# A change to a kernel

A Trainium2 kernel in raw Bass. Each change is traced through the code before it is run; then its result is given, and at the end why.

## The inputs

From the reference program:

~~~python
kernel_name = 'mk_decoder_preln_d1_seqx_r4_79a0c9'
~~~

The reference program's inputs, by name, type and shape:

~~~text
x: float32 [4, 512, 512]
itok_BxS_13_99985: int32 [4, 512]
ctx_2048: float32 [4, 512, 512]
L0_attn_w_gate: float32 [2816, 512]
L0_attn_g_gate: float32 [512]
L0_attn_w_down: float32 [512, 1408]
L0_attn_g_down: float32 [1408]
L0_ffn_gate_w: float32 [8, 512]
L0_ffn_w_gate: float32 [8, 512, 352]
L0_ffn_w_up: float32 [8, 512, 352]
L0_ffn_w_down: float32 [8, 352, 512]
L0_ffn_sw_gate: float32 [512, 704]
L0_ffn_sw_up: float32 [512, 704]
L0_ffn_sw_down: float32 [704, 512]
~~~

## The kernel

This version passes the check below. Parts that the changes do not touch are left out, as marked.

~~~python
from collections import namedtuple
from contextlib import ExitStack
import numpy as np
import concourse.bass as bass
import concourse.mybir as mybir
F32, F16, BF16 = mybir.dt.float32, mybir.dt.float16, mybir.dt.bfloat16
I32 = mybir.dt.int32
ALU = mybir.AluOpType
ACT = mybir.ActivationFunctionType
AX = mybir.AxisListType
P = 128
D = 512
KD = D // P
N = 2048
T = N // P
IA = 1408
KI = IA // P
CW = 352
HALVES = 2
CA = IA // CW
E_B, E_C = 4, 8
J_B = T + E_B - 1
J_C = 2 * T + E_C - 1
VOCAB = 25000
PER_EXPERT = VOCAB // E_B
IC = 352
ICP = 384
IS = 704
SHARES = IS // IC
SLOT = KD * 2 * IC + (ICP // P) * D
LOADS_PER_SLOT = 4
CHUNK = SLOT // LOADS_PER_SLOT
SLOTS = SHARES + E_C
CHUNKS = SLOTS * LOADS_PER_SLOT
assert SHARES == 2 and CHUNK * LOADS_PER_SLOT == SLOT
EPS_LN, EPS_RMS, EPS_Q = 1e-5, 1e-6, 1e-5
MAGIC = 12582912.0
SCALE_B, SCALE_C = 256.0, 64.0
R0 = 24
R1 = R0 + J_C
TILES = SHARES * T + J_C
S_ROUNDS = T - 1
PAIRS = T // 2
SELS = 8
Step = namedtuple("Step", "t u h first")
def pipeline(engine, count, stages, begin=None, end=None, kind=None):
    todo = [(g, stage, *(span[0] if span else (0, count))) for g, stage, *span in stages]
# ... lines 48 to 54 stand in the diff
            for g, stage, lo, hi in todo:
                if lo <= r - g < hi:
                    stage(Step(r - g, (r - g) % 2, (r - g) // 2, r - g))
    if turns == 0:
        straight(range(begin, end))
        return
    straight(range(begin, first))
    with engine.Fori(0, turns) as i:
        for c in range(2):
            for g, stage, _, _ in todo:
                t = first + c - g
                stage(Step(i * 2 + t, t % 2, i + t // 2, t))
    straight(range(first + 2 * turns, end))
# ... lines 68 to 76 stand in the diff
    if s.first < R0:
        return s.h + 1
    return s.h - ((R1 + (R1 + s.u) % 2) // 2 - R0 // 2 - 1)
def output_pair(s):
    k = s.first - (TILES - PAIRS)
    return s.t - (TILES - PAIRS), k % 2, s.h + (k // 2 - s.first // 2)
def before(engine, sem, t, back, per=1):
    if isinstance(t, int) and t < back:
        return
    engine.wait_ge(sem, (t - (back - 1)) * per)
def build(nc, x, tok, wgate, wdown, ggate, gdown, ctxt, gatew, wmoe, out):
    ctx = ExitStack()
    with ctx:
        def sb(name, shape, dt):
            return ctx.enter_context(nc.sbuf_tensor(name, shape, dt))
        def sem(name):
            return ctx.enter_context(nc.semaphore(name))
        def two(name):
            return [sem(f"{name}{i}") for i in range(2)]
        def dram(name, shape, dt):
            return nc.dram_tensor(name, shape, dt, kind="Internal").ap()
        x1_d, x2_d = (dram(n, (N, D), F32) for n in ("x1_d", "x2_d"))
# ... lines 99 to 105 stand in the diff
            def __init__(self, tensor, slot, slots):
                self.flat, self.at, self.end = tensor, slot * SLOT, (slot + slots) * SLOT
            def take(self, n, dt):
                words = n * (2 if dt == F32 else 1)
                view = self.flat[:, self.at:self.at + words]
                self.at += words
                assert self.at <= self.end
                return view if dt == F16 else view.bitcast(dt)
        stage_hi, stage_lo = Carver(w_hi, 0, 4), Carver(w_lo, 0, 4)
        OG = 2 * IA
        wg32 = [stage_hi.take(OG, F32) for _ in range(3)] + [stage_lo.take(OG, F32)]
        wd32 = stage_lo.take(KI * D, F32)
        tern_hi, tern_lo = Carver(w_hi, 4, 2), Carver(w_lo, 4, 2)
        wgT = [tern_hi.take(OG, BF16) for _ in range(3)] + [tern_lo.take(OG, BF16)]
        wdT = tern_lo.take(KI * D, BF16)
        a6h, a6l, a9h, a9l = Carver(w_hi, 6, 1), Carver(w_lo, 6, 1), Carver(w_hi, 9, 1), Carver(w_lo, 9, 1)
        xin = [a6h.take(D, F32) for _ in range(2)]
        xcen = [a6h.take(D, F32) for _ in range(2)]
        xq = [a6l.take(D, BF16) for _ in range(2)]
        xqT = [a6l.take(D, BF16) for _ in range(2)]
        xmag = [a6l.take(D, F32) for _ in range(2)]
        gg = a9h.take(D, F32)
        hA = a9l.take(D, F32)
        ah, al = Carver(w_hi, 0, 4), Carver(w_lo, 0, 4)
        sw = [ah.take(IA, F32) for _ in range(2)]
        swg = [ah.take(IA, F32) for _ in range(2)]
        sil = [ah.take(CW, F32) for _ in range(2)]
        gd = ah.take(IA, F32)
        squares = ah.take(IA, BF16)
        qd = [al.take(IA, BF16) for _ in range(2)]
        qdT = [al.take(IA, BF16) for _ in range(2)]
        xres = [al.take(D, F32) for _ in range(2)]
        x1 = [al.take(D, F32) for _ in range(2)]
        c_hi, c_lo = Carver(w_hi, 7, 2).take(E_B * KD * D, F16), Carver(w_lo, 7, 2).take(E_B * KD * D, F16)
        b9h = Carver(w_hi, 9, 1)
        bs = [b9h.take(D, F32) for _ in range(2)]
        bpT = [b9h.take(2 * D, F16).rearrange("p (a n) -> p a n", a=2) for _ in range(2)]
        s9h, s9l = Carver(w_hi, 9, 1), Carver(w_lo, 9, 1)
        hS = s9h.take(D, F32)
        xS = [s9h.take(D, F32) for _ in range(2)]
# ... lines 146 to 155 stand in the diff
        yrow = [sb(f"yrow{i}", [P, D], F32) for i in range(2)]
        cs = sb("cs", [P, ICP], F32)
        cpT = sb("cpT", [P, 2, ICP], F16)
        eyeF, eyeH, eyeB = sb("eyeF", [P, P], F32), sb("eyeH", [P, P], F16), sb("eyeB", [P, P], BF16)
        onesF = sb("onesF", [P, P], F32)
        onesH, triH = sb("onesH", [P, P], F16), sb("triH", [P, P], F16)
# ... lines 162 to 165 left out
        asum = sb("asum", [P, KD + 2], F32)
# ... lines 167 to 170 left out
        gw32 = sb("gw32", [P, KD * E_C], F32)
        gw_hi, gw_lo = sb("gw_hi", [P, KD * E_C], F16), sb("gw_lo", [P, KD * E_C], F16)
# ... lines 173 to 189 left out
        oh12 = [sb(f"oh{c}_", [P, T, E_C], F32) for c in range(2)]
# ... lines 191 to 211 left out
        wtop = [sb(f"wtop{c}", [P, T], F32) for c in range(2)]
        banks = ctx.enter_context(nc.psum_tensor("banks", [P, 8, 512], F32))
        def bank(b, n=512, at=0):
            return banks[:, b, at:at + n]
# ... lines 216 to 221 left out
        wg_in = [sem(f"wg_in{k}") for k in range(KD)]
# ... lines 223 to 246 left out
        b_hi, b_lo, b_y, b_yev, b_out = sem("b_hi"), sem("b_lo"), sem("b_y"), sem("b_yev"), two("b_out")
        s_x, s_idx, s_y = two("s_x"), sem("s_idx"), two("s_y")
        s_x2, s_st, s_mo, s_rs, s_small = sem("s_x2"), sem("s_st"), sem("s_mo"), sem("s_rs"), sem("s_small")
        s_h, s_hi, s_lo, s_x2out, s_hout = sem("s_h"), sem("s_hi"), sem("s_lo"), two("s_x2out"), two("s_hout")
        s_T, s_ev, s_lg, s_lgev = sem("s_T"), sem("s_ev"), sem("s_lg"), sem("s_lgev")
        pad_done = sem("pad_done")
        exp_done = sem("exp_done")
# ... lines 254 to 259 stand in the diff
        def tiles(ap, t):
            return ap[bass.ds(t * P, P), :]
        def alone(engine, name, s, value):
            engine.wait_ge(s, value)
            engine.sem_inc(passed[name], 1)
        def slot_9_free(engine):
            engine.wait_ge(s_lg, T)
            engine.wait_ge(s_hi, T)
            engine.wait_ge(s_lo, T)
# ... lines 269 to 274 stand in the diff
        @block.sync
        def _(sp):
            sp.dma_start(tokI[:], tok[:]).then_inc(tok_in, 16)
            sp.dma_start(gg, ggate.broadcast_to([P, D])).then_inc(gains_in, 16)
            sp.dma_start(gw32[:], gatew[:]).then_inc(gains_in, 16)
            for k in range(KD):
                sp.dma_start(wg32[k], wgate[:, k * OG:(k + 1) * OG]).then_inc(wg_in[k], 16)
                if k < 2:
                    sp.dma_start(xin[k], tiles(x, k)).then_inc(x_in[k], 16)
            sp.dma_start(wd32, wdown[:]).then_inc(wd_in, 16)
            def load_x(s):
                if isinstance(s.t, int) and s.t < 2:
# ... lines 287 to 289 left out
                sp.dma_start(xin[s.u], tiles(x, s.t)).then_inc(x_in[s.u], 16)
            def load_res(s):
                if isinstance(s.t, int) and s.t == 0:
                    sp.wait_ge(tern_done, KD + 2)
                before(sp, x1_done, s.t, 2)
                sp.dma_start(xres[s.u], tiles(x, s.t)).then_inc(xr_in[s.u], 16)
            def load_ctx(s):
                before(sp, ctx_lo, s.t, 2)
                sp.dma_start(wstage[s.u][:, 0:D], ctxt[:, bass.ds(s.t * D, D)]).then_inc(ctx_in[s.u], 16)
            def store_x1(s):
                sp.wait_ge(x1_done, s.t + 1)
                sp.dma_start(tiles(x1_d, s.t), x1[s.u]).then_inc(x1_out[s.u], 16)
            def store_hb(s):
                sp.wait_ge(hi_done, s.t + 1)
                sp.wait_ge(lo_done, s.t + 1)
                sp.dma_start(tiles(hB_d, s.t), rows[s.u][:]).then_inc(hb_out[s.u], 16)
            stages = [(3, store_x1), (1, load_res), (0, load_ctx), (3, store_hb), (-5, load_x)]
            pipeline(sp, T, stages, end=-2)
            sp.wait_ge(tern_done, KD)
            sp.dma_start(gd, gdown.broadcast_to([P, IA])).then_inc(gd_in, 16)
            pipeline(sp, T, stages, begin=-2)
            def load_w(q, u, wait):
                if wait:
                    sp.wait_ge(wlo_done, q - 1)
                sp.dma_start(wstage[u][:], wmoe[bass.ds(q * P, P), :]).then_inc(w_in[u], 16)
            def b_load(s):
                if isinstance(s.t, int) and s.t < 2:
                    sp.wait_ge(ctx_lo, T)
                load_w(s.t, s.u, not (isinstance(s.t, int) and s.t < 2))
            def b_store(s):
                sp.wait_ge(b_yev, s.t + 1)
                sp.dma_start(tiles(yB_d, s.t), yrow[s.u][:]).then_inc(b_out[s.u], 16)
            pipeline(sp, J_B, [(-1, b_load), (1, b_store)])
            def s_load(s):
                before(sp, s_x2out[s.u], s.h, 1, 16)
                before(sp, s_h, s.t, 2)
                sp.dma_start(xS[s.u], tiles(x1_d, s.t)).then_inc(s_x[s.u], 16)
            def s_storex2(s):
                sp.wait_ge(s_x2, s.t + 1)
                sp.dma_start(tiles(x2_d, s.t), xS[s.u]).then_inc(s_x2out[s.u], 16)
            def s_storeh(s):
                sp.wait_ge(s_hi, s.t + 1)
                sp.wait_ge(s_lo, s.t + 1)
# ... lines 333 to 338 stand in the diff
                if isinstance(s.t, int) and s.t < 2:
# ... lines 340 to 379 stand in the diff
        def _(pool):
            for m in (eyeF, onesF):
                pool.memset(m[:], 0.0 if m is eyeF else 1.0).then_inc(const_steps, 1)
            pool.memset(triH[:], 1.0).then_inc(const_steps, 1)
            pool.memset(onesH[:], 1.0).then_inc(consts, 1)
            pool.memset(powh[:], -0.5).then_inc(consts, 1)
# ... lines 386 to 393 left out
            def rsqrt_chain(done, n0, src, eps, tmp, dst, last):
                pool.tensor_scalar(tmp, src, eps, None, ALU.add).then_inc(done, 1)
                alone(pool, "pool", done, n0 + 1)
                pool.tensor_tensor(dst, tmp, powh[:], ALU.pow).then_inc(last, 1)
            def small_x(s):
                w, n0 = smA[s.u], s.t * 3
                alone(pool, "pool", x_mom, s.t + 1)
# ... lines 401 to 403 left out
                pool.tensor_scalar(w[:, 0:1], mv[s.u][:, 1:2], 1.0 + EPS_RMS, EPS_RMS * EPS_LN, ALU.mult, ALU.add).then_inc(smA_s, 1)
                alone(pool, "pool", smA_s, n0 + 1)
                pool.tensor_tensor(w[:, 1:2], w[:, 0:1], powh[:], ALU.pow).then_inc(smA_s, 1)
                alone(pool, "pool", smA_s, n0 + 2)
                alone(pool, "pool", x_max, s.t + 1)
                pool.tensor_scalar(w[:, 2:3], xmax[s.u][:], w[:, 1:2], EPS_Q, ALU.mult, ALU.max).then_inc(smA_s, 1)
            def gains(s, half):
                at = slice(half * IA // HALVES, (half + 1) * IA // HALVES)
                alone(pool, "pool", sw_done, s.t * CA + (half + 1) * CA // HALVES)
                before(pool, d_q, s.t, 2)
                pool.sem_inc(passed["pool"], 1)
                if isinstance(s.t, int) and s.t == 0:
                    pool.wait_ge(gd_in, 16)
                pool.tensor_tensor(swg[s.u][:, at], sw[s.u][:, at], gd[:, at], ALU.mult).then_inc(swg_done, 1)
            def small_g(s):
                w, n0 = smG[s.u], s.t * 3
                alone(pool, "pool", sq_done, s.t + 1)
                alone(pool, "pool", g_max, s.t + 1)
# ... lines 422 to 424 left out
                pool.tensor_scalar(w[:, 0:1], ssq[s.u][:], 1.0 / IA, EPS_RMS, ALU.mult, ALU.add).then_inc(smG_s, 1)
# ... lines 426 to 428 left out
                pool.tensor_scalar(w[:, 2:3], gmax[s.u][:], w[:, 1:2], EPS_Q, ALU.mult, ALU.max).then_inc(smG_s, 1)
            def small_b(s):
                alone(pool, "pool", mo1, s.t + 1)
                rsqrt_chain(smB_s, s.t, mv1[:, 1:2], EPS_LN, var1[:], rstd1[:], rs1)
            def h_lo(s):
                alone(pool, "pool", hi_done, s.t + 1)
# ... lines 435 to 437 left out
            pipeline(pool, T, [(-2, small_x), (1, small_g), (3, small_b), (0, lambda s: gains(s, 0)),
                               (0, lambda s: gains(s, 1)), (3, h_lo)])
            def gather(s, order, done, index, inv, dst, table, t0=0):
                pool.tensor_copy(index[s.u][:], inv[:, bass.ds(s.t - t0, 1)]).then_inc(order, 1)
                alone(pool, "pool", order, s.t + (1 - t0))
                pool.indirect_dma_start(out=dst[s.u][:] if dst is rows else dst[s.u], out_offset=None, in_=table[:, :],
                                        in_offset=bass.IndirectOffsetOnAxis(ap=index[s.u][:], axis=0)).then_inc(done[s.u], 16)
# ... lines 445 to 447 left out
            def b_gather(s):
                if not (isinstance(s.t, int) and s.t < 2):
                    alone(pool, "pool", b_T, s.t - 1)
                    alone(pool, "pool", b_rows[s.u], s.h * 16)
                gather(s, b_idx, b_rows, idx, invB, rows, hB_d)
            pipeline(pool, J_B, [(-1, b_gather)])
            for u in range(2):
                pool.wait_ge(b_out[u], 16 * ((J_B + 1 - u) // 2))
                pool.wait_ge(b_rows[u], 16 * ((J_B + 1 - u) // 2))
            def s_gather(s):
                if not (isinstance(s.t, int) and s.t < 2):
                    alone(pool, "pool", s_x2, s.t - 1)
                    alone(pool, "pool", s_y[s.u], s.h * 16)
                gather(s, s_idx, s_y, idx, posB, yS, yB_d)
            def s_rstd(s):
                alone(pool, "pool", s_mo, s.t + 1)
                rsqrt_chain(s_small, s.t, mv1[:, 1:2], EPS_LN, var1[:], rstd1[:], s_rs)
            pipeline(pool, T, [(-4, s_gather), (-3, s_rstd)])
            for u in range(2):
                pool.wait_ge(s_hout[u], 16 * HALF)
                pool.wait_ge(s_y[u], 16 * HALF)
            pool.wait_ge(routeC, 1)
            def c_gather(s):
                alone(pool, "pool", c_T, s.t - 1)
                if not (isinstance(s.t, int) and s.t < R0 + 2):
                    alone(pool, "pool", c_rows[s.u], (s.h - R0 // 2) * 16)
# ... lines 474 to 480 stand in the diff
                    slot, n = odd * 2 + i, pair * 2 + i
                    if not (isinstance(pair, int) and pair < 2):
                        alone(pool, "pool", f_o, n - 3)
                        alone(pool, "pool", f_y[slot], turn * 32)
                    for c in range(2):
                        pool.tensor_copy(idf[c][slot][:], posC[c][:, bass.ds(n, 1)]).then_inc(f_idx, 1)
                    alone(pool, "pool", f_idx, n * 2 + 2)
# ... lines 488 to 494 stand in the diff
            act.activation(dqx[0][:], powh[:], ACT.Silu).then_inc(silu_table, 1)
            for k in range(KD):
                act.wait_ge(wg_in[k], 16)
                act.activation(wgT[k], wg32[k], ACT.Abs, accum_out=asum[:, k:k + 1]).then_inc(abs_done, 1)
            act.wait_ge(gains_in, 32)
            act.activation(gw_hi[:], gw32[:], ACT.Copy, scale=SCALE_C).then_inc(gw_done, 1)
# ... lines 501 to 505 left out
            def x_evac(s):
                act.wait_ge(x_T, s.t + 1)
                before(act, gu_done, s.t, 2, CA)
                act.copy(xqT[s.u], bank(4, 256).bitcast(BF16)).then_inc(x_ev, 1)
            def silu(s, c):
# ... lines 511 to 513 left out
                if not (isinstance(s.t, int) and s.t == 0 and c < 2):
                    act.wait_ge(sw_done, s.t * CA + (c - 1))
                act.activation(sil[c % 2], bank(c % 2, CW), ACT.Silu, scale=dqx[s.u][:]).then_inc(sil_done, 1)
            def dequant_x(s):
                act.wait_ge(smA_s, (s.t + 1) * 3)
                before(act, sw_done, s.t, 2, CA)
                if isinstance(s.t, int) and s.t == 0:
# ... lines 521 to 543 left out
            def ctx_split(s):
                act.wait_ge(ctx_in[s.u], (s.h + 1) * 16)
                act.activation(c_hi[:, bass.ds(s.t * D, D)], wstage[s.u][:, 0:D], ACT.Copy, scale=SCALE_B).then_inc(ctx_hi, 1)
# ... lines 547 to 554 left out
            for half in range(2):
                at = slice(half * OG, (half + 1) * OG)
                act.activation(wdT[:, at], wd32[:, at], ACT.Abs, accum_out=asum[:, KD + half:KD + half + 1]).then_inc(abs_done, 1)
# ... lines 558 to 563 left out
            def split_hi(s, q, u, h):
                act.wait_ge(w_in[u], (h + 1) * 16)
                act.activation(w_hi[:, bass.ds(q * CHUNK, CHUNK)], wstage[u][:], ACT.Copy, scale=SCALE_C).then_inc(whi_done, 1)
            def b_evac(s):
                act.wait_ge(b_T, s.t + 1)
                before(act, b_t, s.t, 2)
                act.copy(hT[s.u][:].rearrange("p a n -> p (a n)"), bank(0).bitcast(F16)).then_inc(b_ev, 1)
            def b_silu(s):
                act.wait_ge(b_t, s.t + 1)
                before(act, b_aT, s.t, 2)
                act.activation(bs[s.u], bank(1 + s.u), ACT.Silu, scale=1.0 / SCALE_B).then_inc(b_sil, 1)
            def b_split(s):
                act.wait_ge(b_aT, s.t + 1)
                before(act, b_y, s.t, 2)
                act.copy(bpT[s.u][:, 0, :], bank(3)).then_inc(b_hi, 1)
# ... lines 579 to 587 left out
            def s_evac(s):
                act.wait_ge(s_T, s.t + 1)
                before(act, s_lg, s.t, 1)
                act.copy(hTS.rearrange("p a n -> p (a n)"), bank(0).bitcast(F16)).then_inc(s_ev, 1)
            def s_w(s):
                if isinstance(s.t, int) and s.t == W_FREE:
                    slot_9_free(act)
                q, odd = s.t + J_B, J_B % 2
                c = s.u + odd
                split_hi(s, q, c % 2, s.h + (J_B // 2 + c // 2))
            def c_evac(s):
                act.wait_ge(c_T, s.t + 1)
                before(act, c_gu, s.t, 2)
                act.copy(hT[s.u][:].rearrange("p a n -> p (a n)"), bank(0).bitcast(F16)).then_inc(c_ev, 1)
            def c_silu(s):
                act.wait_ge(c_gu, s.t + 1)
                before(act, c_pT, s.t, 1)
                act.activation(cs[:, 0:IC], bank(1 + s.u, IC), ACT.Silu, scale=1.0 / SCALE_C).then_inc(c_sil, 1)
            def c_split(s):
                act.wait_ge(c_pT, s.t + 1)
                before(act, c_dn, s.t, 1)
                act.copy(cpT[:, 0, :], bank(5, ICP)).then_inc(c_hi_s, 1)
            act.wait_ge(b_y, J_B)
# ... lines 611 to 617 left out
        def _(dve):
# ... lines 619 to 623 left out
            def routing(experts, tiles_, chosen, inv, experts_of, pos, done, rank_sums, inv_sums, n_mm, n_inv, n_sel, beside):
# ... lines 625 to 644 left out
                for c, one in enumerate(chosen):
# ... lines 646 to 659 left out
                    for t in range(T):
# ... lines 661 to 664 left out
                        dve.tensor_scalar(selJ[n % SELS][:, 0:tiles_], iotaF[:, 0:tiles_], rF[:, 2, t:t + 1], tokid[:, t:t + 1],
                                          ALU.is_equal, ALU.mult).then_inc(sel_done, 1)
# ... lines 667 to 671 left out
                dve.sem_inc(done, 1)
# ... lines 673 to 692 left out
            def x_center(s):
# ... lines 694 to 697 left out
                dve.scalar_tensor_tensor(out=xcen[s.u], in0=xin[s.u], scalar=mv[s.u][:, 0:1], in1=gg,
                                         op0=ALU.subtract, op1=ALU.mult).then_inc(x_cen, 1)
# ... lines 700 to 702 left out
            def x_factor(s):
# ... lines 704 to 707 left out
                dve.tensor_scalar(cx[s.u][:], cx[s.u][:], smA[s.u][:, 1:2], 127.0, ALU.mult, ALU.mult).then_inc(x_small, 1)
            def g_factor(s):
# ... lines 710 to 713 left out
                dve.tensor_scalar(cg[s.u][:], cg[s.u][:], smG[s.u][:, 1:2], 127.0, ALU.mult, ALU.mult).then_inc(g_small, 1)
# ... lines 715 to 718 left out
            def swiglu(s, c):
# ... lines 720 to 724 left out
                dve.scalar_tensor_tensor(out=sw[s.u][:, c * CW:(c + 1) * CW], in0=bank(2 + c % 2, CW), scalar=dqx[s.u][:],
                                         in1=sil[c % 2], op0=ALU.mult, op1=ALU.mult).then_inc(sw_done, 1)
# ... lines 727 to 734 left out
            def residual1(s):
# ... lines 736 to 740 left out
                dve.scalar_tensor_tensor(out=x1[s.u], in0=bank(7), scalar=dqg[s.u][:], in1=xres[s.u],
                                         op0=ALU.mult, op1=ALU.add).then_inc(x1_done, 1)
# ... lines 743 to 750 left out
            def norm1(s):
# ... lines 752 to 754 left out
                dve.tensor_scalar(hA, x1[s.u], mv1[:, 0:1], rstd1[:], ALU.subtract, ALU.mult).then_inc(h_done, 1)
            def ctx_rest(s):
                dve.wait_ge(ctx_hi, s.t + 1)
                at = bass.ds(s.t * D, D)
                dve.scalar_tensor_tensor(out=c_lo[:, at], in0=wstage[s.u][:, 0:D], scalar=SCALE_B, in1=c_hi[:, at],
                                         op0=ALU.mult, op1=ALU.subtract).then_inc(ctx_lo, 1)
# ... lines 761 to 765 left out
            dve.scalar_tensor_tensor(out=gw_lo[:], in0=gw32[:], scalar=SCALE_C, in1=gw_hi[:],
                                     op0=ALU.mult, op1=ALU.subtract).then_inc(gw_done, 1)
# ... lines 768 to 787 left out
            def split_lo(q, u):
                at = bass.ds(q * CHUNK, CHUNK)
                dve.wait_ge(whi_done, q + 1)
                dve.scalar_tensor_tensor(out=w_lo[:, at], in0=wstage[u][:], scalar=SCALE_C, in1=w_hi[:, at],
                                         op0=ALU.mult, op1=ALU.subtract).then_inc(wlo_done, 1)
            def b_prod(s):
                dve.wait_ge(b_sil, s.t + 1)
                dve.tensor_tensor(bs[s.u], bank(1 + s.u), bs[s.u], ALU.mult).then_inc(b_a, 1)
            def b_rest(s):
                dve.wait_ge(b_hi, s.t + 1)
                dve.tensor_tensor(bpT[s.u][:, 1, :], bank(3), bpT[s.u][:, 0, :], ALU.subtract).then_inc(b_lo, 1)
            def b_rows_out(s):
                dve.wait_ge(b_y, s.t + 1)
                before(dve, b_out[s.u], s.h, 1, 16)
                dve.tensor_copy(yrow[s.u][:], bank(4 + s.u)).then_inc(b_yev, 1)
            pipeline(dve, J_B, [(0, b_prod), (0, b_rest), (1, b_rows_out), (0, lambda s: split_lo(s.t, s.u))])
            def residual2(s):
                dve.wait_ge(s_x[s.u], (s.h + 1) * 16)
                dve.wait_ge(s_y[s.u], (s.h + 1) * 16)
                dve.scalar_tensor_tensor(out=xS[s.u], in0=yS[s.u], scalar=1.0 / SCALE_B ** 2, in1=xS[s.u],
                                         op0=ALU.mult, op1=ALU.add).then_inc(s_x2, 1)
# ... lines 809 to 811 left out
                alone(dve, "dve", s_st, s.t + 1)
# ... lines 813 to 815 left out
            def norm2(s):
# ... lines 817 to 819 left out
                dve.tensor_scalar(hS, xS[s.u], mv1[:, 0:1], rstd1[:], ALU.subtract, ALU.mult).then_inc(s_h, 1)
# ... lines 821 to 823 left out
            def keep_logits(s):
                dve.wait_ge(s_lg, s.t + 1)
                dve.tensor_scalar(logits[:, bass.ds(s.t, 1), :].rearrange("p a e -> p (a e)"), bank(7, E_C),
                                  1.0 / SCALE_C, None, ALU.mult).then_inc(s_lgev, 1)
            def s_w(s):
                if isinstance(s.t, int) and s.t == W_FREE:
                    slot_9_free(dve)
                split_lo(s.t + J_B, (s.u + J_B) % 2)
            def c_prod(s):
                dve.wait_ge(c_sil, s.t + 1)
                dve.tensor_tensor(cs[:, 0:IC], bank(3 + s.u, IC), cs[:, 0:IC], ALU.mult).then_inc(c_p, 1)
            def c_rest(s):
# ... lines 836 to 845 stand in the diff
            beside_stages = [(0, c_prod), (-1, s_w, (0, W_REST)), (0, c_rest), (1, c_rows_out)]
            pipeline(dve, TILES, [(-3, residual2, (0, T)), (0, c_prod), (-1, keep_logits, (0, T)), (-3, norm2, (0, T)),
                                  (-1, s_w, (0, W_REST)), (-3, s_rest, (0, T)), (0, c_rest), (1, c_rows_out)], end=S_ROUNDS)
            rounds_beside = iter(range(S_ROUNDS, TILES))
            def beside():
                r = next(rounds_beside)
                pipeline(dve, TILES, beside_stages, begin=r, end=r + 1)
# ... lines 853 to 857 left out
            for c in range(2):
                step(dve.tensor_reduce(m12[:, c, :], rt2[:], AX.X, ALU.max))
                step(dve.tensor_tensor(oh12[c][:], rt2[:], over_e(m12[:, c, :]), ALU.not_equal))
                step(dve.tensor_scalar(oh12[c][:], oh12[c][:], 64.0, None, ALU.mult))
                step(dve.tensor_tensor(oh12[c][:], oh12[c][:], iota_e, ALU.add))
                step(dve.tensor_reduce(wsum[:], oh12[c][:], AX.X, ALU.min))
                step(dve.tensor_tensor(oh12[c][:], iota_e, over_e(wsum[:]), ALU.is_equal))
                if c == 0:
                    step(dve.tensor_scalar(rt[:], oh12[c][:], -3.0e38, None, ALU.mult))
                    step(dve.tensor_tensor(rt2[:], rt2[:], rt[:], ALU.add))
# ... lines 868 to 870 left out
            step(dve.tensor_tensor(oh[:], oh12[0][:], oh12[1][:], ALU.add))
            routing(E_C, J_C, oh12, invC, expC, posC, routeC, bank(7, (T + 1) * E_C), bank(7, J_C, 256), 2, T, 2 * T, beside)
            dve.wait_ge(exp_done, 2)
            step(dve.tensor_reduce(wsum[:], rt[:], AX.X, ALU.add))
            step(dve.reciprocal(wsum[:], wsum[:]))
            step(dve.tensor_scalar(wsum[:], wsum[:], 1.0 / SCALE_C ** 2, None, ALU.mult))
            for c in range(2):
                step(dve.tensor_tensor(rt2[:], oh12[c][:], rt[:], ALU.mult))
                step(dve.tensor_reduce(posF[:], rt2[:], AX.X, ALU.add))
# ... lines 880 to 900 stand in the diff
                E = experts
                pe.wait_ge(route_mm, n_mm + 1)
                pe.matmul(bank(b, (T + 1) * E), onesH[:], ohsum[:, :, 0:E], start=True, stop=False)
                pe.matmul(bank(b, T * E), triH[:], oh[:, :, 0:E], start=False, stop=True).then_inc(route_mm, 1)
            def route_inverse(to, tiles_, numbers, count, n_sel):
                for n in numbers:
                    pe.wait_ge(sel_done, n_sel + 2 * n + 2)
                    pe.matmul(to, selR[n % SELS][:], selJ[n % SELS][:, 0:tiles_],
# ... lines 909 to 912 left out
            route_inverse(bank(7, J_B), J_B, range(T), T, 0)
            pe.wait_ge(abs_done, KD)
            pe.wait_ge(routeB, 1)
            pe.matmul(bank(7, KD, 128), onesF[:], asum[:, 0:KD], start=True, stop=True).then_inc(tot_done, 1)
            def x_turn(s):
                pe.wait_ge(x_q, s.t + 1)
                before(pe, x_ev, s.t, 1)
                for k in range(KD):
                    mm = pe.transpose(bank(4, 256).bitcast(BF16)[:, k * P:(k + 1) * P], xq[s.u][:, k * P:(k + 1) * P], eyeB[:])
                mm.then_inc(x_T, 1)
            def gate_up(s, c):
                if c == 0:
                    if isinstance(s.t, int) and s.t == 0:
                        pe.wait_ge(tern_done, KD)
                    pe.wait_ge(x_ev, s.t + 1)
                if not (isinstance(s.t, int) and s.t == 0 and c < 2):
                    pe.wait_ge(sw_done, s.t * CA + (c - 1))
                for half in range(2):
                    at = half * IA + c * CW
                    for k in range(KD):
                        mm = pe.matmul(bank(2 * half + c % 2, CW), xqT[s.u][:, k * P:(k + 1) * P], wgT[k][:, at:at + CW],
                                       start=(k == 0), stop=(k == KD - 1))
                mm.then_inc(gu_done, 1)
            def d_turn(s):
                pe.wait_ge(d_q, s.t + 1)
                before(pe, d_ev, s.t, 1)
                for k in range(KI):
                    mm = pe.transpose(wide(5, IA // 2).bitcast(BF16)[:, k * P:(k + 1) * P], qd[s.u][:, k * P:(k + 1) * P], eyeB[:])
                mm.then_inc(d_T, 1)
            def down(s):
                if isinstance(s.t, int) and s.t == 0:
                    pe.wait_ge(tern_done, KD + 2)
                pe.wait_ge(d_ev, s.t + 1)
                before(pe, x1_done, s.t, 1)
                for k in range(KI):
                    mm = pe.matmul(bank(7), qdT[s.u][:, k * P:(k + 1) * P], wdT[:, k * D:(k + 1) * D],
                                   start=(k == 0), stop=(k == KI - 1))
                mm.then_inc(z_done, 1)
            stages = [(0, lambda s: gate_up(s, 0)), (2, d_turn), (0, lambda s: gate_up(s, 1)), (2, down),
                      (0, lambda s: gate_up(s, 2)), (0, lambda s: gate_up(s, 3)), (-1, x_turn)]
            pipeline(pe, T, stages, end=1)
            pe.wait_ge(abs_done, KD + 2)
            pe.matmul(bank(7, 2), onesF[:], asum[:, KD:KD + 2], start=True, stop=True).then_inc(tot_done, 1)
            pipeline(pe, T, stages, begin=1)
            def turn_rows(s, rows_in, count, evacuated, done):
                pe.wait_ge(rows_in, count * 16)
                before(pe, evacuated, s.t, 1)
# ... lines 960 to 969 stand in the diff
            expert = {}
            def b_first(s):
                pe.wait_ge(b_ev, s.t + 1)
                before(pe, b_a, s.t, 2)
                pe.sem_inc(passed["pe"], 1)
                e = pe.value_load(expB[0:1, bass.ds(s.t, 1)], min_val=0, max_val=E_B - 1)
                split_product(bank(1 + s.u), lambda k, p: hT[s.u][:, p * KD + k, :],
                              lambda k, p: (c_hi, c_lo)[p][:, bass.ds(e * (KD * D) + k * D, D)], KD).then_inc(b_t, 1)
            def b_turn_a(s):
                pe.wait_ge(b_a, s.t + 1)
                before(pe, b_lo, s.t, 1)
                for k in range(KD):
                    mm = pe.transpose(bank(3, P, k * P), bs[s.u][:, k * P:(k + 1) * P], eyeF[:])
                mm.then_inc(b_aT, 1)
            def b_second(s):
# ... lines 985 to 987 left out
                e = pe.value_load(expB[0:1, bass.ds(s.t, 1)], min_val=0, max_val=E_B - 1)
                split_product(bank(4 + s.u), lambda k, p: bpT[s.u][:, p, k * P:(k + 1) * P],
                              lambda k, p: (c_hi, c_lo)[p][:, bass.ds(e * (KD * D) + k * D, D)], KD).then_inc(b_y, 1)
            pe.wait_ge(ctx_lo, T)
            pe.wait_ge(x1_done, T)
            pipeline(pe, J_B, [(0, b_first), (-1, b_turn), (1, b_second), (0, b_turn_a)])
            def s_turn(s):
# ... lines 995 to 997 left out
                for k in range(2 * KD):
                    mm = pe.transpose(bank(0).bitcast(F16)[:, k * P:(k + 1) * P], rowsS[s.u][:, k * P:(k + 1) * P], eyeH[:])
                mm.then_inc(s_T, 1)
            def s_router(s):
                pe.wait_ge(s_ev, s.t + 1)
                before(pe, s_lgev, s.t, 1)
                split_product(bank(7, E_C), lambda k, p: hTS[:, p * KD + k, :],
                              lambda k, p: (gw_hi, gw_lo)[p][:, k * E_C:(k + 1) * E_C], KD).then_inc(s_lg, 1)
            def c_turn(s):
                pe.wait_ge(s_ev, min(s.t + 1, T) if isinstance(s.t, int) else T if routed(s) or s.first >= R1 else s.t + 1)
                turn_rows(s, (c_rows if routed(s) else c_shared)[s.u], rows_count(s), c_ev, c_T)
            def slot_of(s):
                if not routed(s):
                    return shared_part(s)[1] * SLOT
                e = pe.value_load(expC[0:1, bass.ds(s.t - R0, 1)], min_val=0, max_val=E_C - 1)
                return e * SLOT + SHARES * SLOT
            def weights(slot, p, at, n):
                return (w_hi, w_lo)[p][:, bass.ds(slot + at, n)]
            def c_gate_up(s):
# ... lines 1017 to 1019 left out
                slot = slot_of(s)
                for half in range(2):
                    mm = split_product(bank(1 + 2 * half + s.u, IC), lambda k, p: hT[s.u][:, p * KD + k, :],
                                       lambda k, p: weights(slot, p, (2 * k + half) * IC, IC), KD)
                mm.then_inc(c_gu, 1)
            def c_turn_p(s):
                pe.wait_ge(c_p, s.t + 1)
                before(pe, c_lo_s, s.t, 1)
                for k in range(ICP // P):
# ... lines 1029 to 1040 stand in the diff
            pe.wait_ge(b_yev, J_B)
            pe.wait_ge(pad_done, 1)
            pipeline(pe, TILES, [(0, c_gate_up), (-1, c_turn), (-1, s_router, (0, T)), (1, c_down), (-2, s_turn, (0, T)),
                                 (0, c_turn_p)], end=S_ROUNDS)
            pipeline(pe, TILES, c_stages, begin=S_ROUNDS, end=S_ROUNDS + 1)
            pe.wait_ge(s_lgev, T)
            route_sums(E_C, 2, 7)
            pipeline(pe, TILES, c_stages, begin=S_ROUNDS + 1, end=S_ROUNDS + 3)
            for r in range(S_ROUNDS + 3, S_ROUNDS + 7):
                pipeline(pe, TILES, c_stages, begin=r, end=r + 1)
                n = (r - S_ROUNDS - 3) * (T // 2)
                route_inverse(bank(7, J_C, 256), J_C, range(n, n + T // 2), 2 * T, 2 * T)
            pipeline(pe, TILES, c_stages, begin=S_ROUNDS + 7, end=R0)
            pe.wait_ge(routeC, 1)
            pe.wait_ge(wlo_done, CHUNKS)
            pipeline(pe, TILES, c_stages, begin=R0, kind=(R0, R1))
def layouts(x, tok, w_gate, g_gate, w_down, g_down, ctx, gate_w, we_gate, we_up, we_down, sw_gate, sw_up, sw_down):
    def steps(w):
# ... lines 1059 to 1061 left out
    def slot(gate, up, down):
        both = np.concatenate([steps(gate), steps(up)], axis=2).reshape(P, -1)
        return np.concatenate([both, steps(padded(down, ICP)).reshape(P, -1)], axis=1)
    parts = [slice(h * IC, (h + 1) * IC) for h in range(SHARES)]
    slots = [slot(sw_gate[:, a], sw_up[:, a], sw_down[a]) for a in parts]
    slots += [slot(we_gate[e], we_up[e], we_down[e]) for e in range(E_C)]
    moe = np.concatenate(slots, axis=1)
    return {
        "x": x.reshape(N, D),
        "tok": tok.reshape(T, P).T,
        "wgate": steps(w_gate.T).reshape(P, -1),
        "wdown": steps(w_down.T).reshape(P, -1),
        "ggate": g_gate.reshape(1, D),
        "gdown": g_down.reshape(1, IA),
        "ctxt": np.concatenate([steps(ctx[e].T) for e in range(E_B)], axis=1).reshape(P, -1),
        "gatew": steps(gate_w.T).reshape(P, -1),
# ... lines 1078 to 1092 left out
~~~

## The check

Each version is built for the chip and then run in the instruction-level simulator with its race detector on. The run must end, and the outputs must be finite and agree with the reference within bounds. A version can fail by a data race, a semaphore race, a deadlock, NaN or inf, wrong values, a read of memory that it has not written, or a refusal by the build. The simulator fills memory that was never written with NaN and refuses most reads of bytes that still belong to an earlier tile. The race detector takes semaphore waits and drains, with what follows from them, as order. Queue order serves between TensorE's matmuls and transposes, except in the row-tile case below; on another engine it does not order a compute instruction's write after an earlier compute instruction's read, whatever the distance. It also counts as data races, when nothing orders them, two engines on one PSUM bank and 32-partition quadrant, reads included; two matmuls from different row tiles of one tiling mode into one bank and quadrant; and two Pool instructions in which different Q7 cores both read or both write the same 16 partitions, the cores being counted from each operand's start partition. A wait on an engine's compute instruction covers its earlier compute instructions. Most reads of SBUF or PSUM bytes last written under another tensor's name are refused, padding included.

## Change 1, to the kernel above

~~~diff
--- before.py
+++ after.py
@@ -48,7 +48,7 @@
     begin = min(g + lo for g, _, lo, _ in todo) if begin is None else begin
     end = max(g + hi for g, _, _, hi in todo) if end is None else end
     k_lo, k_hi = kind or (0, count)
-    first = max(begin, max(g + max(lo + 2, k_lo) for g, _, lo, _ in todo))
+    first = max(begin, max(g + max(lo, k_lo) + 2 for g, _, lo, _ in todo))
     turns = max(0, (min(end, min(g + min(hi, k_hi) for g, _, _, hi in todo)) - first) // 2)
     def straight(rounds):
         for r in rounds:
@@ -68,9 +68,12 @@
 def routed(s):
     return R0 <= s.first < R1
 def shared_part(s):
-    skip = 0 if s.first < R0 else J_C
-    k = s.first - skip
-    return s.h + (k // SHARES - s.first // 2), k % SHARES, s.t - skip
+    k = s.first - (0 if s.first < R0 else J_C)
+    return s.h + (k // SHARES - s.first // 2), k % SHARES
+def results_before(s):
+    if routed(s):
+        return s.t - (R0 - R0 // SHARES)
+    return shared_part(s)[0] + (0 if s.first < R0 else J_C)
 def rows_count(s):
     if routed(s):
         return s.h - (R0 // 2 - 1)
@@ -99,7 +102,7 @@
         hB_d, hC_d = (dram(n, (N, 2 * D), F16) for n in ("hB_d", "hC_d"))
         yB_d = dram("yB_d", (J_B * P, D), F32)
         yC_d = dram("yC_d", (J_C * P, D), F32)
-        yS_d = dram("yS_d", (SHARES * N, D), F32)
+        x3_d = dram("x3_d", (N, D), F32)
         w_hi = sb("w_hi", [P, SLOTS * SLOT], F16)
         w_lo = sb("w_lo", [P, SLOTS * SLOT], F16)
         class Carver:
@@ -146,10 +149,9 @@
         hTS = s9h.take(2 * D, F16).rearrange("p (a n) -> p a n", n=P)
         yS = [s9l.take(D, F32) for _ in range(2)]
         rowsS = [s9l.take(2 * D, F16) for _ in range(2)]
-        fh, fl = Carver(w_hi, SHARES, 3), Carver(w_lo, SHARES, 3)
+        fh, fl = Carver(w_hi, SHARES, 2), Carver(w_lo, SHARES, 2)
         xF = [fh.take(D, F32) for _ in range(4)]
-        shF = [fl.take(SHARES * D, F32).rearrange("p (a n) -> p a n", a=SHARES) for _ in range(4)]
-        yF = [[carver.take(D, F32) for _ in range(4)] for carver in (fh, fl)]
+        yF = [[fl.take(D, F32) for _ in range(4)] for _ in range(2)]
         wstage = [sb(f"wstage{i}", [P, CHUNK], F32) for i in range(2)]
         rows = [sb(f"rows{i}", [P, 2 * D], F16) for i in range(2)]
         hT = [sb(f"hT{i}", [P, 2 * KD, P], F16) for i in range(2)]
@@ -254,6 +256,7 @@
         c_idx, c_shared, c_rows, c_T, c_ev = sem("c_idx"), two("c_shared"), two("c_rows"), sem("c_T"), sem("c_ev")
         c_gu, c_sil, c_p, c_pT = sem("c_gu"), sem("c_sil"), sem("c_p"), sem("c_pT")
         c_hi_s, c_lo_s, c_dn, c_yev, c_out = sem("c_phi"), sem("c_plo"), sem("c_dn"), sem("c_yev"), two("c_out")
+        sh_x, sh_out = sem("sh_x"), sem("sh_out")
         f_idx, f_a, f_o = sem("f_idx"), sem("f_a"), sem("f_o")
         f_x, f_y, f_out = ([sem(f"{n}{i}") for i in range(4)] for n in ("f_x", "f_y", "f_out"))
         HALF = T // 2
@@ -269,6 +272,7 @@
             for u in range(2):
                 engine.wait_ge(s_hout[u], 16 * HALF)
                 engine.wait_ge(s_x2out[u], 16 * HALF)
+        last = (TILES - PAIRS, TILES)
         W_REST = CHUNKS - J_B
         W_FREE = (SLOTS - 1) * LOADS_PER_SLOT - J_B
         block = ctx.enter_context(nc.Block())
@@ -333,6 +337,7 @@
                 sp.dma_start(tiles(hC_d, s.t), rowsS[s.u]).then_inc(s_hout[s.u], 16)
             def s_stored(s):
                 alone(sp, "sp", s_hout[s.u], (s.h + 1) * 16)
+                alone(sp, "sp", s_x2out[s.u], (s.h + 1) * 16)
             def s_loadw(s):
                 load_w(s.t + J_B, (s.u + J_B) % 2, True)
             def c_rows_in(s):
@@ -340,40 +345,52 @@
                     sp.wait_ge(b_T, J_B)
                 before(sp, c_T, s.t, 2)
                 sp.dma_start(rows[s.u][:], tiles(hC_d, shared_part(s)[0])).then_inc(c_shared[s.u], 16)
+            def c_sum_in(s):
+                tile, half = shared_part(s)
+                if half > 0:
+                    return
+                if isinstance(s.t, int) and s.t == 0:
+                    sp.wait_ge(b_out[0], 16 * ((J_B + 1) // 2))
+                if isinstance(s.t, int) and s.first == R1 + (R1 - J_C) % SHARES:
+                    sp.wait_ge(c_out[0], 16 * ((J_C + 1) // 2))
+                if not (isinstance(s.t, int) and s.t == 0):
+                    alone(sp, "sp", sh_out, tile * 16)
+                sp.dma_start(yrow[0][:], tiles(x2_d, tile)).then_inc(sh_x, 16)
             def c_store(s):
-                sp.wait_ge(c_yev, s.t + 1)
-                to = tiles(yC_d, s.t - R0) if routed(s) else tiles(yS_d, shared_part(s)[2])
-                sp.dma_start(to, yrow[s.u][:]).then_inc(c_out[s.u], 16)
+                if routed(s):
+                    sp.wait_ge(c_yev, results_before(s) + 1)
+                    sp.dma_start(tiles(yC_d, s.t - R0), yrow[s.u][:]).then_inc(c_out[s.u], 16)
+                    return
+                tile, half = shared_part(s)
+                if half == SHARES - 1:
+                    sp.wait_ge(c_yev, results_before(s) + 1)
+                    sp.dma_start(tiles(x3_d, tile), yrow[0][:]).then_inc(sh_out, 16)
             sp.wait_ge(x1_out[0], 16 * HALF)
             sp.wait_ge(x1_out[1], 16 * HALF)
             sp.wait_ge(b_y, J_B)
             shared_first, shared_last = (0, R0), (R1, TILES)
             pipeline(sp, TILES, [(-2, s_stored, (0, T)), (-2, c_rows_in, shared_first), (-3, s_storex2, (0, T)),
-                                 (-3, s_storeh, (0, T)), (-5, s_load, (0, T)), (-2, s_loadw, (0, W_REST)), (1, c_store)],
+                                 (-3, s_storeh, (0, T)), (-5, s_load, (0, T)), (-2, s_loadw, (0, W_REST)), (1, c_store), (0, c_sum_in, shared_first)],
                      end=S_ROUNDS)
-            pipeline(sp, TILES, [(-2, c_rows_in, shared_first), (-2, s_loadw, (0, W_REST)), (1, c_store)],
+            pipeline(sp, TILES, [(-2, c_rows_in, shared_first), (-2, s_loadw, (0, W_REST)), (1, c_store), (0, c_sum_in, shared_first)],
                      begin=S_ROUNDS, end=R0)
             pipeline(sp, TILES, [(1, c_store)], begin=R0, end=R1 - 2, kind=(R0, R1))
             def f_load(s):
                 pair, odd, turn = output_pair(s)
                 if isinstance(pair, int) and pair == 0:
                     sp.wait_ge(c_dn, R1)
-                alone(sp, "sp", c_out[s.u], (s.h + 1) * 16)
-                alone(sp, "sp", c_out[1 - s.u], (s.h + s.u) * 16)
+                alone(sp, "sp", sh_out, (pair + 1) * 32)
                 for i in range(2):
                     slot, t = odd * 2 + i, pair * 2 + i
                     if not (isinstance(pair, int) and pair < 2):
                         alone(sp, "sp", f_out[slot], turn * 16)
-                    sp.dma_start(xF[slot], tiles(x2_d, t)).then_inc(f_x[slot], 16)
-                    halves = yS_d[bass.ds(t * (SHARES * P), SHARES * P), :].rearrange("(a p) d -> p a d", p=P)
-                    sp.dma_start(shF[slot], halves).then_inc(f_x[slot], 16)
+                    sp.dma_start(xF[slot], tiles(x3_d, t)).then_inc(f_x[slot], 16)
             def f_store(s):
                 pair, odd, _ = output_pair(s)
                 for i in range(2):
                     alone(sp, "sp", f_o, pair * 2 + (i + 1))
                     sp.dma_start(tiles(out, pair * 2 + i), xF[odd * 2 + i]).then_inc(f_out[odd * 2 + i], 16)
-            last = (TILES - PAIRS, TILES)
-            pipeline(sp, TILES, [(-2, c_rows_in, shared_last), (1, c_store), (3, f_store, last), (2, f_load, last)], begin=R1 - 2)
+            pipeline(sp, TILES, [(-2, c_rows_in, shared_last), (1, c_store), (0, c_sum_in, shared_last), (3, f_store, last), (1, f_load, last)], begin=R1 - 2)
             for slot in range(4):
                 sp.wait_ge(f_out[slot], 16 * T // 4)
         @block.gpsimd
@@ -474,7 +491,7 @@
                 gather(s, c_idx, c_rows, idx, invC, rows, hC_d, R0)
             pipeline(pool, TILES, [(-1, c_gather, (R0, R1))], kind=(R0, R1))
             for u in range(2):
-                pool.wait_ge(c_out[u], 16 * ((R1 + 1 - u) // 2))
+                pool.wait_ge(c_out[u], 16 * ((J_C + 1 - u) // 2))
             def f_gather(s):
                 pair, odd, turn = output_pair(s)
                 for i in range(2):
@@ -488,7 +505,7 @@
                     for c in range(2):
                         pool.indirect_dma_start(out=yF[c][slot], out_offset=None, in_=yC_d[:, :],
                                                 in_offset=bass.IndirectOffsetOnAxis(ap=idf[c][slot][:], axis=0)).then_inc(f_y[slot], 16)
-            pipeline(pool, TILES, [(1, f_gather, (TILES - PAIRS, TILES))])
+            pipeline(pool, TILES, [(1, f_gather, last)])
         @block.scalar
         def _(act):
             act.wait_ge(consts, CONSTS)
@@ -836,10 +853,20 @@
                 dve.wait_ge(c_hi_s, s.t + 1)
                 dve.tensor_tensor(cpT[:, 1, :], bank(5, ICP), cpT[:, 0, :], ALU.subtract).then_inc(c_lo_s, 1)
             def c_rows_out(s):
+                if not routed(s):
+                    tile, half = shared_part(s)
+                    if half == SHARES - 1:
+                        dve.wait_ge(c_dn, s.t + 1)
+                        dve.wait_ge(sh_x, (tile + 1) * 16)
+                        dve.scalar_tensor_tensor(out=yrow[0][:], in0=bank(6), scalar=1.0 / SCALE_C ** 2, in1=yrow[0][:],
+                                                 op0=ALU.mult, op1=ALU.add).then_inc(c_yev, 1)
+                    return
                 dve.wait_ge(c_dn, s.t + 1)
-                if isinstance(s.t, int) and s.t < 2:
-                    dve.wait_ge(b_out[s.u], 16 * ((J_B + 1 - s.u) // 2))
-                before(dve, c_out[s.u], s.h, 1, 16)
+                if isinstance(s.t, int) and s.t == R0:
+                    dve.wait_ge(sh_out, R0 // SHARES * 16)
+                    dve.wait_ge(b_out[1], 16 * (J_B // 2))
+                if not (isinstance(s.t, int) and s.t < R0 + 2):
+                    dve.wait_ge(c_out[s.u], (s.h - R0 // 2) * 16)
                 dve.tensor_copy(yrow[s.u][:], bank(6)).then_inc(c_yev, 1)
             dve.wait_ge(b_y, J_B)
             dve.memset(cs[:, IC:ICP], 0.0).then_inc(pad_done, 1)
@@ -880,21 +907,19 @@
                 step(dve.tensor_tensor(wtop[c][:], posF[:], wsum[:], ALU.mult))
             pipeline(dve, TILES, beside_stages, begin=next(rounds_beside), end=R0)
             pipeline(dve, TILES, [(0, c_prod), (0, c_rest), (1, c_rows_out)], begin=R0, end=R1 + 2, kind=(R0, R1))
-            def f_sum(s):
+            def f_sum(s, i):
                 pair, odd, turn = output_pair(s)
-                for i in range(2):
-                    slot, n = odd * 2 + i, pair * 2 + i
-                    terms = ((shF[slot][:, 0, :], 1.0 / SCALE_C ** 2), (shF[slot][:, 1, :], 1.0 / SCALE_C ** 2),
-                             (yF[0][slot], wtop[0][:, bass.ds(n, 1)]), (yF[1][slot], wtop[1][:, bass.ds(n, 1)]))
-                    dve.wait_ge(f_x[slot], (turn + 1) * 32)
-                    for k, (term, factor) in enumerate(terms):
-                        if k > 0:
-                            dve.wait_ge(f_a, n * 3 + k)
-                        if k == 2:
-                            dve.wait_ge(f_y[slot], (turn + 1) * 32)
-                        dve.scalar_tensor_tensor(out=xF[slot], in0=term, scalar=factor, in1=xF[slot],
-                                                 op0=ALU.mult, op1=ALU.add).then_inc(f_a if k < 3 else f_o, 1)
-            pipeline(dve, TILES, [(0, c_prod), (0, c_rest), (1, c_rows_out), (2, f_sum, (TILES - PAIRS, TILES))], begin=R1 + 2)
+                slot, n = odd * 2 + i, pair * 2 + i
+                terms = ((yF[0][slot], wtop[0][:, bass.ds(n, 1)], f_a), (yF[1][slot], wtop[1][:, bass.ds(n, 1)], f_o))
+                dve.wait_ge(f_x[slot], (turn + 1) * 16)
+                dve.wait_ge(f_y[slot], (turn + 1) * 32)
+                for k, (term, factor, done) in enumerate(terms):
+                    if k > 0:
+                        dve.wait_ge(f_a, n + 1)
+                    dve.scalar_tensor_tensor(out=xF[slot], in0=term, scalar=factor, in1=xF[slot],
+                                             op0=ALU.mult, op1=ALU.add).then_inc(done, 1)
+            pipeline(dve, TILES, [(0, c_prod), (2, lambda s: f_sum(s, 0), last), (0, c_rest), (1, c_rows_out),
+                                  (2, lambda s: f_sum(s, 1), last)], begin=R1 + 2)
         @block.tensor
         def _(pe):
             def route_sums(experts, n_mm, b):
@@ -960,10 +985,11 @@
                 for k in range(2 * KD):
                     mm = pe.transpose(bank(0).bitcast(F16)[:, k * P:(k + 1) * P], rows[s.u][:, k * P:(k + 1) * P], eyeH[:])
                 mm.then_inc(done, 1)
-            def split_product(to, a, w, steps):
+            def split_product(to, a, w, steps, begins=True, ends=True):
                 for k in range(steps):
                     for n, (pa, pw) in enumerate(((0, 0), (0, 1), (1, 0))):
-                        mm = pe.matmul(to, a(k, pa), w(k, pw), start=(k == 0 and n == 0), stop=(k == steps - 1 and n == 2))
+                        mm = pe.matmul(to, a(k, pa), w(k, pw), start=(begins and k == 0 and n == 0),
+                                       stop=(ends and k == steps - 1 and n == 2))
                 return mm
             def b_turn(s):
                 turn_rows(s, b_rows[s.u], s.h + 1, b_ev, b_T)
@@ -1029,12 +1055,15 @@
                     mm = pe.transpose(bank(5, P, k * P), cs[:, k * P:(k + 1) * P], eyeF[:])
                 mm.then_inc(c_pT, 1)
             def c_down(s):
+                half = 0 if routed(s) else shared_part(s)[1]
                 pe.wait_ge(c_lo_s, s.t + 1)
-                before(pe, c_yev, s.t, 1)
+                if half == 0 and not (isinstance(s.t, int) and s.t == 0):
+                    pe.wait_ge(c_yev, results_before(s))
                 pe.sem_inc(passed["pe"], 1)
                 slot = slot_of(s)
                 split_product(bank(6), lambda k, p: cpT[:, p, k * P:(k + 1) * P],
-                              lambda k, p: weights(slot, p, KD * 2 * IC + k * D, D), ICP // P).then_inc(c_dn, 1)
+                              lambda k, p: weights(slot, p, KD * 2 * IC + k * D, D), ICP // P,
+                              half == 0, routed(s) or half == SHARES - 1).then_inc(c_dn, 1)
             c_stages = [(0, c_gate_up), (-1, c_turn), (1, c_down), (0, c_turn_p)]
             pe.wait_ge(gw_done, 2)
             pe.wait_ge(wlo_done, SHARES * LOADS_PER_SLOT)
~~~

### Trace

1. The diff, in order.
- `pipeline`: `first` becomes `max(lo, k_lo) + 2`.
- `shared_part` returns two values; `results_before` is new.
- `yS_d` gives way to `x3_d` [N, D]. `shF` is gone; `xF` (w_hi) and `yF` (w_lo) share slots 2–3.
- New semaphores `sh_x` and `sh_out`; `last` moves up.
- SP: `s_stored` also waits `s_x2out`; new `c_sum_in` loads x2 into `yrow[0]`; `c_store` splits by kind; `f_load` reads `x3_d` one round earlier.
- Pool: final `c_out` counts change.
- DVE: `c_rows_out` adds bank 6 onto `yrow[0]` for shared tiles; `f_sum` has two terms.
- PE: `split_product` gains `begins`/`ends`; `c_down` accumulates both halves in bank 6.

2. Constants: T=16, J_B=19, J_C=39, TILES=71, R0=24, R1=63, PAIRS=8, `last`=(63,71), S_ROUNDS=15, SLOT=4·704+3·512=4352.

3. Indices. For t=22, 23, `shared_part` gives tile 11, halves 0, 1. For t=63, k=24 and h=31, so the tile is 31+(12−31)=12, half 0; t=64 gives tile 12, half 1; t=70 gives tile 15, half 1. Loops step by two, so the half is always a Python integer. `c_yev` now rises once per shared tile and once per routed task. `results_before`: t=24 gives 12, t=62 gives 50, tile 12 gives 51 (12+39), tile 15 gives 54. These match the true counts.

4. Loop starts. Do the integer special cases still run straight? SP `(1, c_store)` from 24 with kind (24,63): first=1+24+2=27, so t=23, 24, 25 are straight and the loop starts at t=26. DVE: first=27, end min 63, loop 27..62, straight 63 and 64. PE: first=27, end 62, 17 turns to 61, then straight. The old value 25 would have put t=24 in the loop; the new one leaves `s.t == R0` and `s.t < R0 + 2` integer. The last SP pipeline has first=68 against a minimum end of 69, so zero turns: `pair` and the test for 63 are integers there.

5. Bank 6. Half 0 waits `c_yev >= results_before`, starts with `begins`; half 1 has no start and ends the group. Does anything else clear bank 6 between? `c_turn` uses bank 0, `c_gate_up` banks 1–4, `c_turn_p` bank 5, router and routing bank 7. The Trainium skill says a first-flag clears bits of its own bank and quadrants only, so the partial sum survives. DVE reads after `c_dn >= t+1` of half 1, and the next writer waits for that read's `c_yev`. No collision.

6. DVE half 0 returns early and loses its `c_dn` wait. Could `c_rest` overwrite `cpT` too soon? ACT's `before(act, c_dn, s.t, 1)` precedes `c_hi_s`, which `c_rest` awaits. Order follows through ACT.

7. `yrow[0]`, first trip: `c_sum_in` t=0 waits `b_out[0]` 16·10=160, the ten even stores of J_B=19. The DMA raises `sh_x`; DVE at t=1 waits 16, writes in place, `c_yev`=1; `c_store` waits 1 and raises `sh_out`. Tile 1 at SP round 2: `c_store` t=1 is listed before `c_sum_in`, which waits `sh_out` 16. Middle, loop from round 3: t=4+2i gives tile i+2 and wait (i+2)·16, equal to all stores issued. Only one store and one load are ever in flight on each semaphore, so an early partial count cannot stand in for another DMA.

8. Is `x2_d` written before that read? `s_storex2` of t is at round t−3, and `s_stored` at t−2 waits `s_x2out[u]` for (h+1)·16 in full. Tile k is read at round 2k (tiles 12 to 15 at rounds 63, 65, 67, 69), at or after k−2 for every k, on the same issuing engine. The next store on that parity comes at round t−1, so the count is unambiguous. The Trainium skill says two DMAs are ordered only by the completion semaphore; that wait is present.

9. Handover to routed: DVE t=24 waits `sh_out` 12·16=192 and `b_out[1]` 16·9=144, covering `yrow[0]` and, for t=25, `yrow[1]`. t=26 waits `c_out[0]` (13−12)·16=16. Handover back: t=63 waits `c_out[0]` 16·20=320; even tasks 24..62 number 20. Its store of t=62 is issued just before in round 63. Pool's counts are 20 and 19, exactly the routed stores.

10. Deadlock on SP? At round 2k SP blocks on `c_yev` k, from DVE round 2k. That round needs `c_rows_in` t=2k and 2k+1 (SP rounds 2k−2 and 2k−1), weight chunk t=2k+1 (SP round 2k−1), `s_load` t=2k+3 and `s_storeh` t=2k+1 (SP round 2k−2) and `sh_x` of tile k−1 (SP round 2k−2). PE `c_down` t=2k−1 has no `c_yev` wait. All were issued earlier, so no cycle.

11. Tail. SP round 64: `f_load` pair 0 waits `c_dn` 63, so routed reads of slots 2–3 are done, then `sh_out` 32. DVE round 65 runs `f_sum(0,0)` before `c_rows_out` t=64; its load is SP round 64, its gathers need only routed stores. SP round 65 then stores tile 12 and loads tile 13 after `sh_out` 13·16. Pair 7 at SP round 71 needs 16 tiles: tile 15's `c_store` (t=70) is earlier in that round, and DVE produces it in round 71 before `f_sum(7,·)` in round 72. DVE round 71's `f_sum(6,0)` needs SP round 70, which needs 14 tiles stored (round 67). Does that round also wait for its slot? `f_store` pair 4 precedes it and needs `f_o` 10 from DVE round 69. It closes.

12. `f_sum`: one load gives `f_x` (turn+1)·16; two gathers give 32. Loop 67..70: k=2, turn=i+1, matching pair 2 onward. `f_a` rises once per n and the second term waits n+1; `f_o` once per n, so Pool's `f_o >= n − 3` still covers row n−4. Space: `xF` 4·1024=4096 and `yF` 8·1024=8192, both under 8704. `yF` overwrites w_lo only after `c_out` has 39 stores, hence after `c_dn` 63.

13. Values: both halves carry SCALE_C², the sum is scaled once and added to x2; routed terms use `wtop` as before. `scalar_tensor_tensor` has one PSUM input, which is legal. Of the unseen lines, ACT's pipeline has to be relied on, whose steps are unchanged.

14. Weighing: counts, buffers and round order all close. The riskiest new access is the x2 load into `yrow[0]`, closed by `alone(sp, "sp", sh_out, tile * 16)` and, at t=63, by the `c_out[0]` wait. The forecast is a pass; the remaining doubt lies in register or semaphore budgets and lines left out.

Verdict before the run: it passes the check (chance of passing: 86 in 100).

### Result

The version passed the check.

## Why change 1 passed

A near version failed with a data race:

~~~text
RaceCondition: Single-core race (core 0)
WRITE(yrow0) without proper synchronization with prior op READ(yrow0) that updates sh_out to 192, but this WRITE only waited on sh_out >= 176. The prior op is SDMA packets on HWDGE queue of SP (qSPDynamicHW) engines 0,1,2,3,4,5,6,7,8,9,10,11,12,13,14,15 (#243 on engine 0).
Prior Instruction I-728 :  SP DMACopy wait:S[c_yev]>=12 out=[dt.float32@x3_d_set+720896:[[512, 128], [1, 512]]] in=[dt.float32@yrow0_set:[[512, 128], [1, 512]]] queue=qSPDynamicHW mode=Copy oob_is_err=True cce_op=AluOpType.bypass single_packet=False ant_dge_precooked=True  update:S[sh_out]+=16
[cut]
~~~

From that version to this one:

~~~diff
--- before.py
+++ after.py
@@ -49,5 +49,5 @@
     end = max(g + hi for g, _, _, hi in todo) if end is None else end
     k_lo, k_hi = kind or (0, count)
-    first = max(begin, max(g + max(lo + 2, k_lo) for g, _, lo, _ in todo))
+    first = max(begin, max(g + max(lo, k_lo) + 2 for g, _, lo, _ in todo))
     turns = max(0, (min(end, min(g + min(hi, k_hi) for g, _, _, hi in todo)) - first) // 2)
     def straight(rounds):
~~~

The place that could most easily have broken is the handover of `yrow[0]` from shared tiles to routed tasks. `dve.wait_ge(sh_out, R0 // SHARES * 16)` is emitted only when `s.t` is the integer `R0`. In the hardware loop of the DVE pipeline with `begin=R0`, `s.t` is an expression, so the test is silently false.

With `max(lo + 2, k_lo)`, the DVE pipeline with `begin=R0` starts its loop at max(24, 25) = 25. There `(1, c_rows_out)` has t=24 as an expression. It skips that wait and takes `dve.wait_ge(c_out[s.u], (s.h - R0 // 2) * 16)`, which is 0.

The near version's message fits. The prior store goes to `x3_d` at offset 720896 = 11·128·512, so tile 11, raising `sh_out` to 192. The write had only 176 behind it, likely inherited through `sh_x` from `alone(sp, "sp", sh_out, tile * 16)` at tile 11.

With `max(lo, k_lo) + 2` the loop starts at 27. Tasks 24 and 25 run straight, so 192 is waited for and the `s.t < R0 + 2` test holds too. The rule comes from the code (`isinstance` guards) and the message: a DVE write needs a wait covering SP's earlier DMA read of the same bytes. The simulator pass settles nothing about the chip.

The trace in hindsight. The forecast was right. Step 4 decided it: "The old value 25 would have put t=24 in the loop" is exactly the near version's fault, and step 9 gave the 192 that its message names. 

Recounted: DVE loop 27..62, PE 17 turns, `c_out` 320, `f_store` pair 4 at SP round 70 with `f_o` 10, space 4096 and 8192 against 8704. Step 14 named the x2 load into `yrow[0]` as riskiest; the near run failed instead at the `yrow[0]` handover to task 24, which step 9 had closed.

Step 13 leaned on ACT's pipeline, left out. The pass settles the doubts over register and semaphore budgets for this build.

To carry over. When a change adds a wait guarded by an integer test on the step, compute the loop's first round for each pipeline with its stage offsets, and check that the guarded step still runs unrolled.
